# A change to a kernel

A Trainium2 kernel in raw Bass. Each change is traced through the code before it is run; then its result is given, and at the end why.

## The inputs

From the reference program:

~~~python
kernel_name = 'mk_conv_seq_d2_conv_nhwc128_r2_6e53fd'
~~~

The reference program's inputs, by name, type and shape:

~~~text
x: float32 [1, 256, 256, 64]
L0_conv_mask: float32 [1, 256, 256]
L0_conv_ln_w: float32 [64]
L0_conv_ln_b: float32 [64]
L0_conv_W_ap: float32 [64, 64]
L0_conv_b_ap: float32 [64]
L0_conv_W_ag: float32 [64, 64]
L0_conv_b_ag: float32 [64]
L0_conv_W_bp: float32 [64, 64]
L0_conv_b_bp: float32 [64]
L0_conv_W_bg: float32 [64, 64]
L0_conv_b_bg: float32 [64]
L0_conv_W_z: float32 [64, 64]
L0_conv_b_z: float32 [64]
L1_conv_ln1_w: float32 [64]
L1_conv_ln1_b: float32 [64]
L1_conv_left1: float32 [64, 64]
L1_conv_left2: float32 [64, 64]
L1_conv_right1: float32 [64, 64]
L1_conv_right2: float32 [64, 64]
L1_conv_ln2_w: float32 [64]
L1_conv_ln2_b: float32 [64]
L1_conv_out_w: float32 [64, 64]
L1_conv_gate: float32 [64, 64]
~~~

## The kernel

This version passes the check below. Parts that the changes do not touch are left out, as marked.

~~~python
from contextlib import ExitStack
import concourse.bass as bass
from concourse import mybir
F32 = mybir.dt.float32
BF16 = mybir.dt.bfloat16
ALU = mybir.AluOpType
ACT = mybir.ActivationFunctionType
P = 128
C = 64
N = 256
HALVES = N // P
EPS = 1e-5
ROOT_C = C ** 0.5
COLS = 8
STEPS = P // COLS
GRP = 16
GROUPS = P // GRP
CHUNKS = HALVES * GROUPS
CG = 8
GROUPS_C = C // CG
RING = 4
START = 4
def after(n):
    return START + 1 + n
QUADRANTS = [("z", 0, 0), ("z", 1, 0), ("z", 0, 1), ("z", 1, 1),
             ("x", 0, 0), ("x", 1, 0), ("x", 1, 1), ("x", 0, 1),
             ("p", 1, 1), ("p", 1, 0), ("p", 0, 0), ("p", 0, 1)]
X_BASE, P_BASE, M_END = 4 * STEPS, 8 * STEPS, 12 * STEPS
def step(m):
    kind, rh, ch = QUADRANTS[m // STEPS]
    return kind, rh, ch, COLS * (m % STEPS)
def chunk_of(k):
    gens = [(0, "rhs", "col", 0), (0, "lhs", "row", 0), (0, "lhs", "row", 1), (0, "rhs", "col", 1)]
    if k < 4 * CHUNKS:
        layer, op, kind, half = gens[k // CHUNKS]
        i = k % CHUNKS
    elif k < 6 * CHUNKS:
        layer, op, kind, half = 1, ("lhs", "rhs")[k % 2], "row", 1
        i = (k - 4 * CHUNKS) // 2
    else:
        layer, op, kind, half = 1, ("rhs", "lhs")[k // CHUNKS - 6], "row", 0
        i = k % CHUNKS
    return layer, op, kind, half, i % GROUPS, i // GROUPS
DIRECT = CHUNKS
K_END = 8 * CHUNKS
LOAD_OF = {}
for _k in range(DIRECT, K_END):
    if _k < 4 * CHUNKS:
        LOAD_OF[_k] = _k
    elif _k < 6 * CHUNKS:
# ... lines 51 to 53 left out
FIRST_OF = {}
LAST_OF = {_k: _k for _k in range(DIRECT)}
for _k in range(DIRECT, K_END):
    FIRST_OF.setdefault(LOAD_OF[_k], _k)
    LAST_OF[LOAD_OF[_k]] = _k
# ... lines 59 to 123 stand in the diff
    if MASK_FIRST <= t < MASK_TWO:
        return [t - MASK_FIRST]
    if MASK_TWO <= t < MASK_TWO + C // 8:
# ... lines 127 to 154 stand in the diff
            groups += 1
    return before
GROUPS_BEFORE = count_groups()
# ... lines 158 to 170 stand in the diff
def triangle_layers(nc, x, mask, ln_w, ln_b, W_ap, b_ap, W_ag, b_ag, W_bp, b_bp, W_bg, b_bg,
                    W_z, b_z, ln1_w, ln1_b, left1, left2, right1, right2, ln2_w, ln2_b, out_w,
                    gate, out):
    x3, out3 = x[0], out[0]
    xt_dram = [nc.dram_tensor(f"xt{n}", [HALVES, P, GROUPS, N, GRP], BF16).ap() for n in range(2)]
    xcol_dram = nc.dram_tensor("xcol", [HALVES, P, P, P], BF16).ap()
    x1_dram = nc.dram_tensor("x1", [N, N, C], F32).ap()
    spill_dram = [nc.dram_tensor(f"spill{n}", [P, HALVES, C, P], F32).ap() for n in range(2)]
    with ExitStack() as ctx:
        def sb(name, shape, dt=F32):
            return ctx.enter_context(nc.sbuf_tensor(name, shape, dt))
        def sem(name):
            return ctx.enter_context(nc.semaphore(name))
        operand = {"lhs": sb("lhs", [P, HALVES, C, P]), "rhs": sb("rhs", [P, HALVES, C, P])}
        quad = sb("quad", [P, P, C])
        chunk = sb("chunk", [P, 2, P * GRP], BF16)
# ... lines 187 to 193 left out
        xt = sb("xt", [P, 2, GROUPS, GRP, GRP], BF16)
# ... lines 195 to 198 left out
        stats = sb("stats", [P, 2, COLS, 3])
# ... lines 200 to 213 left out
        ps_t = ctx.enter_context(nc.psum_tensor("ps_t", [P, COLS // 2, P], F32))
        ps_w = ctx.enter_context(nc.psum_tensor("ps_w", [P, COLS, C], F32))
        ps_x = ctx.enter_context(nc.psum_tensor("ps_x", [P, 2, COLS, P], BF16))
        ps_g = [ps_x[:, n].bitcast(F32).rearrange("p t c -> p (t c)").rearrange(
            "p (t c) -> p t c", c=C) for n in range(2)]
        loaded = sem("loaded")
        zeroed = sem("zeroed")
        idents, basics = sem("idents"), sem("basics")
        prep_v, prep_pe = sem("prep_v"), sem("prep_pe")
        ready = sem("ready")
# ... lines 224 to 229 stand in the diff
        col_done = sem("col_done")
        col_stored = [sem(f"col_stored{n}") for n in range(4)]
        spilled = [[sem(f"spilled{n}{kh}") for kh in range(HALVES)] for n in range(2)]
        restored = [sem(f"restored{n}") for n in range(2)]
        stats_done, var_done, rooted = sem("stats_done"), sem("var_done"), sem("rooted")
        centred_v, centred_p = sem("centred_v"), sem("centred_p")
        normed, high_done, low_done = sem("normed"), sem("high_done"), sem("low_done")
        x_turned, xt_done = sem("x_turned"), sem("xt_done")
        projected, gated, made = sem("projected"), sem("gated"), sem("made")
        masked_p, masked_v = sem("masked_p"), sem("masked_v")
        contracted, quad_done = sem("contracted"), sem("quad_done")
        turned, turned_out = sem("turned"), sem("turned_out")
        mixed, added = sem("mixed"), sem("added")
        gate_mm, gate_sig, scaled, summed = (sem("gate_mm"), sem("gate_sig"), sem("scaled"),
                                             sem("summed"))
# ... lines 245 to 248 left out
        scratch = quad[:, :, :].rearrange("p j c -> p (j c)")
        at = [0]
        def temp(rows, width):
            at[0] += width
            assert at[0] <= 6144
            return scratch[0:rows, at[0] - width:at[0]]
        staged = [scratch[:, 6144 + 512 * n:6144 + 512 * (n + 1)].bitcast(BF16) for n in range(4)]
        sig_staged = [sig[:, n].rearrange("p c t -> p (c t)").bitcast(BF16) for n in range(2)]
        SIG_STAGED = 52
        def col_buffer(m):
            if m < 2 * STEPS:
                return chunk[:, (m // 2) % 2, P * COLS * (m % 2):P * COLS * (m % 2 + 1)]
# ... lines 261 to 266 stand in the diff
            (w_gate, gate, None, None, None, 1),
        ]
        raw = [temp(C, C if s[2] is None else 2 * C) for s in sets]
        scaled_w = [temp(C, C if s[2] is None else 2 * C) for s in sets]
        bias_row = [temp(1, 2 * C) if s[3] is not None else None for s in sets]
        norm_w = [temp(C, 1) for _ in range(2)]
        norm_b = [temp(C, 1) for _ in range(2)]
        fold = temp(C, P)
        put_bias = [temp(C, P) for _ in range(2)]
        bz = temp(P, C)
        bz_rest = [temp(P, C) for _ in range(2)]
        bz_part = [temp(P, C // 2).bitcast(BF16) for _ in range(3)]
# ... lines 279 to 282 left out
        def row(v):
            return v.rearrange("(a c) -> a c", a=1)
        loads = []
        for n, (dst, wg, wv, bg, bv, layer) in enumerate(sets):
# ... lines 287 to 302 left out
        def by_vector(columns):
            return columns.rearrange("p (j g r) -> p j g r", g=GROUPS, r=GRP)
        block = ctx.enter_context(nc.Block())
        @block.sync
        def _(sp):
            for s in x_stored:
                sp.sem_inc(s, 16)
            def load_x(m):
                kind, rh, ch, c0 = step(m)
                sp.wait_ge(*centred_by(m - RING))
                if m - RING >= X_BASE:
                    sp.wait_ge(x_stored[m % RING], 16 * ((m - RING - X_BASE) // RING + 2))
                if m == P_BASE:
                    for n in range(RING):
                        sp.wait_ge(x_stored[n], 16 * (4 * STEPS // RING + 1))
                src = x1_dram if kind == "p" else x3
                sp.dma_start(xin[:, m % RING], src[rh * P:(rh + 1) * P, ch * P + c0:ch * P + c0 + COLS, :]
# ... lines 320 to 340 stand in the diff
                if w == 0:
                    for b in range(2):
                        sp.wait_ge(xt_stored[b], 16 * 32)
                sp.wait_ge(gate_spread, after(w - 1))
                sp.dma_start(gchunk.rearrange("p (g j r) -> p g j r", g=GROUPS, r=GRP),
                             xt_dram[1][rh, :, :, ch * P + c0:ch * P + c0 + GRP, :]
                             ).then_inc(gchunk_landed, 16)
            def store_x(m):
                _, rh, ch, c0 = step(m)
                sp.wait_ge(added, after(m - X_BASE))
                sp.dma_start(x1_dram[rh * P:(rh + 1) * P, ch * P + c0:ch * P + c0 + COLS, :],
                             xin[:, m % RING]).then_inc(x_stored[m % RING], 16)
            def store_xt(m):
                kind, rh, ch, c0 = step(m)
                pair = m // 2
                sp.wait_ge(xt_done, after(m))
                sp.dma_start(xt_dram[kind == "x"][rh, :, :, ch * P + c0 - COLS:ch * P + c0 + COLS, :],
                             xt[:, pair % 2]).then_inc(xt_stored[pair % 2], 16)
            def store_cols(m):
                _, rh, _, c0 = step(m)
                sp.wait_ge(col_done, after(m))
# ... lines 362 to 364 left out
            def store_out(m):
                _, rh, ch, c0 = step(m)
                sp.wait_ge(summed, after(m - P_BASE))
                sp.dma_start(out3[rh * P:(rh + 1) * P, ch * P + c0:ch * P + c0 + COLS, :],
                             xin[:, m % RING]).then_inc(x_stored[m % RING], 16)
            def spill(layer, kh, part):
                if layer == 0:
                    if kh == 0:
                        sp.wait_ge(masked_p, 2 * C // 4 + C // 16 * (part + 1))
                    else:
                        sp.wait_ge(masked_v, 2 * (part + 1))
                else:
                    sp.wait_ge(made, after(2 * (NEEDS[4] - (0 if kh else CHUNKS)) - 1))
                cs = slice(C // 4 * part, C // 4 * (part + 1))
                sp.dma_start(spill_dram[layer][:, kh, cs, :],
                             operand["lhs" if layer == 0 else "rhs"][:, kh, cs, :]
                             ).then_inc(spilled[layer][kh], 16)
            def restore(layer, group):
                q = 2 if layer == 0 else 6
                if group == 0:
                    for kh in range(HALVES):
                        sp.wait_ge(spilled[layer][kh], 16 * 4)
                sp.wait_ge(contracted, after(GROUPS_C * q + group))
# ... lines 388 to 428 stand in the diff
                sp.wait_ge(x_stored[n], 16 * (1 + 8 * STEPS // RING))
        @block.gpsimd
        def _(pool):
            g = nc.gpsimd
# ... lines 433 to 435 left out
            for n in range(2):
                last = g.memset(w_out[n][:, :], 0.0)
            last.then_inc(zeroed, 1)
# ... lines 439 to 444 left out
            def mask_operand(n):
                kh, c = n // (C // 4) % 2, 4 * (n % (C // 4))
                op, table = ("rhs", mask_kj) if n < 2 * C // 4 else ("lhs", mask_ki)
                if n == 0:
                    pool.wait_ge(ready, 1)
                if c == 0:
                    pool.wait_ge(made, after(CHUNKS * (n // (C // 4) + 1) - 1))
                part = operand[op][:, kh, c:c + 4, :]
                g.tensor_tensor(part, part, table[:, kh, 0:P].unsqueeze(1).broadcast_to([P, 4, P]),
                                ALU.mult).then_inc(masked_p, 1)
            def root(m):
                pool.wait_ge(normed, after(m - 2))
                pool.wait_ge(var_done, after(m))
                g.tensor_tensor(rstd[:, m % 2], var[:, m % 2], minus_half[:, :], ALU.pow
                                ).then_inc(rooted, 1)
            def centre(m):
# ... lines 461 to 466 stand in the diff
                    pool.wait_ge(low_done, after(m - 2))
                src, lo = (quad[:, c0:c0 + COLS, :], 0) if kind == "p" else (xin[:, m % RING], 1)
                g.tensor_tensor(xc[:, h, :, lo:], src[:, :, lo:],
                                stats[:, h, :, 1:2].broadcast_to([P, COLS, C - lo]),
                                ALU.subtract).then_inc(centred_p, 1)
            def add_residual(m):
                pool.wait_ge(scaled, after(m - P_BASE))
                pool.wait_ge(x_landed[m % RING], 16 * (m // RING + 1))
# ... lines 475 to 491 stand in the diff
            for s in (high_done, xt_done, col_done, gated, quad_done, turned_out, gate_sig):
                act.sem_inc(s, START)
            act.wait_ge(idents, 3)
            def gates(h):
                s = h % 2
                act.wait_ge(projected, after(h))
                act.wait_ge(made, after(h - 2))
                if h in (64, 65):
                    act.wait_ge(col_stored[s], 16 * STEPS // 2)
                    act.wait_ge(col_stored[s + 2], 16 * STEPS // 2)
                v = banks[s][:, :, :].rearrange("p b (t c) -> p c (b t)", c=2 * C)
                a.activation(sig[:, s], v[:, 0:C, :], ACT.Sigmoid).then_inc(gated, 1)
            def high(m):
                h = m % 2
                act.wait_ge(normed, after(m))
# ... lines 507 to 509 left out
            def turn_out(m):
                o = m - X_BASE
                act.wait_ge(turned, after(o))
                act.wait_ge(mixed, after(o - 1))
                if m < P_BASE:
                    a.activation(opair[:, :, :], ps_t[:, :, :], ACT.Copy).then_inc(turned_out, 1)
                else:
                    a.activation(opair[:, :, :], ps_t[:, :, :], ACT.Identity, scale=ln2[:, 0:1],
                                 bias=ln2[:, 1:2]).then_inc(turned_out, 1)
            def xt_out(m):
                h, pair = m % 2, m // 2
                act.wait_ge(x_turned, after(m))
                if pair >= 2:
                    act.wait_ge(xt_stored[pair % 2], 16 * (pair // 2))
                a.activation(xt[:, pair % 2, :, COLS * h:COLS * (h + 1), :].rearrange("p g j r -> p j g r"),
                             ps_x[:, h].rearrange("p j (g r) -> p j g r", r=GRP), ACT.Copy
                             ).then_inc(xt_done, 1)
            def col_out(m):
                act.wait_ge(x_turned, after(m))
                if m < 2 * STEPS:
                    act.wait_ge(projected, after(m - 4))
                elif m < SIG_STAGED:
                    if m == 2 * STEPS:
                        act.wait_ge(ready, 1)
                    if m - 4 >= 2 * STEPS:
                        act.wait_ge(col_stored[m % 4], 16 * ((m - 4 - 2 * STEPS) // 4 + 1))
                else:
                    act.wait_ge(made, after(2 * NEEDS[0] - 1))
                    if m - 2 >= SIG_STAGED:
                        act.wait_ge(col_stored[(m - 2) % 4], 16 * ((m - 2 - 2 * STEPS) // 4 + 1))
                a.activation(col_buffer(m).rearrange("p (j r) -> p j r", r=P), ps_x[:, m % 2], ACT.Copy
                             ).then_inc(col_done, 1)
            def gate_out(m):
                n, h = m - P_BASE, m % 2
                act.wait_ge(gate_mm, after(n))
                act.wait_ge(summed, after(n - 2))
                if n < 2:
                    act.wait_ge(x_turned, after(P_BASE - 1))
                a.activation(gt[:, h], ps_g[h], ACT.Sigmoid).then_inc(gate_sig, 1)
            def fill_quadrant(e):
                q, n = e // GROUPS_C, e % GROUPS_C
                if e == 0:
                    for b in range(4):
                        act.wait_ge(col_stored[b], 16 * (SIG_STAGED - 2 * STEPS) // 4)
                if q > 4 and n == 0:
                    act.wait_ge(*centred_by(P_BASE + (q - 4) * STEPS - 1))
                    act.wait_ge(*centred_by(P_BASE + (q - 4) * STEPS - 2))
                act.wait_ge(contracted, after(e))
                a.activation(quad[:, :, n * CG:(n + 1) * CG],
# ... lines 559 to 584 stand in the diff
            for s in (stats_done, var_done, centred_v, normed, low_done, made, added, scaled,
                      gate_spread):
                dve.sem_inc(s, START)
            chain = [0]
# ... lines 589 to 597 left out
            def prepare():
# ... lines 599 to 602 left out
                for h in range(2):
                    last = v.tensor_scalar(fold[:, h * C + 1:(h + 1) * C], ident[0:C, 1:C], ROOT_C, None,
# ... lines 605 to 611 left out
                for n, s in enumerate(sets):
                    last = v.tensor_scalar(scaled_w[n], raw[n], norm_w[s[5]], None, ALU.mult)
# ... lines 614 to 621 left out
            def keep_prepared():
                dve.wait_ge(prep_pe, 1)
                for n, s in enumerate(sets):
                    w = C if s[2] is None else 2 * C
                    last = v.tensor_copy(s[0][:, 0, :], prep_ps[n][:, 0:w])
# ... lines 627 to 629 left out
                for n, s in enumerate(sets):
                    w = C if s[2] is None else 2 * C
                    last = v.tensor_tensor(s[0][:, 1, :], prep_ps[n][:, 0:w], s[0][:, 0, :],
                                           ALU.subtract)
                last.then_inc(ready, 1)
            def make(h):
                layer, op, kind, half, group, other = chunk_of(h // 2)
# ... lines 637 to 648 left out
                dst = operand[op][:, other, :, GRP * group + COLS * s:GRP * group + COLS * (s + 1)]
                ps = banks[s][:, :, :].rearrange("p b (t c) -> p c (b t)", c=2 * C)
                v.tensor_tensor(dst, ps[:, C:2 * C, :], sig[:, s], ALU.mult).then_inc(made, 1)
            def mask_group(q, group):
                op, low_kh, high_kh = VECTOR_MASKS[q]
                table, half = (mask_ki, P * (q == 1)) if op == "lhs" else (mask_kj, P)
# ... lines 655 to 658 left out
            def statistics(m):
                kind, _, _, c0 = step(m)
# ... lines 661 to 666 left out
                if kind == "p":
                    dve.wait_ge(quad_done, after(GROUPS_C * (5 + (m - P_BASE) // STEPS) - 1))
                for c in range(0, COLS, 2):
# ... lines 670 to 673 left out
                    last = v.bn_stats(stats[:, h, c:c + 2, :].rearrange("p a s -> p (a s)"),
                                      src.rearrange("p a c -> p c a"))
                last.then_inc(stats_done, 1)
            def variance(m):
# ... lines 678 to 680 left out
                v.tensor_tensor(var[:, h], stats[:, h, :, 2], c_eps[:, :], ALU.add).then_inc(var_done, 1)
            def add(m):
                dve.wait_ge(mixed, after(m - X_BASE))
                dve.wait_ge(x_landed[m % RING], 16 * (m // RING + 1))
                v.tensor_tensor(xin[:, m % RING], xin[:, m % RING], ps_w[:, :, :], ALU.add
                                ).then_inc(added, 1)
            def centre(m):
                kind, _, _, c0 = step(m)
                h = m % 2
                if m - 2 >= P_BASE:
                    dve.wait_ge(turned, after(m - X_BASE - 2))
# ... lines 692 to 698 left out
            def normalise(m):
                h, lo = m % 2, 0 if m >= P_BASE else 1
                dve.wait_ge(*centred_by(m))
                dve.wait_ge(rooted, after(m))
                v.tensor_tensor(xc[:, h, :, lo:], xc[:, h, :, lo:],
                                rstd[:, h].unsqueeze(2).broadcast_to([P, COLS, C - lo]),
                                ALU.mult).then_inc(normed, 1)
            def low(m):
                h = m % 2
                dve.wait_ge(high_done, after(m))
                v.tensor_tensor(split[:, h, :, 1, 1:], xc[:, h, :, 1:], split[:, h, :, 0, 1:],
                                ALU.subtract).then_inc(low_done, 1)
            def scale(m):
                n, h = m - P_BASE, m % 2
                dve.wait_ge(gate_sig, after(n))
                dve.wait_ge(mixed, after(m - X_BASE))
                v.tensor_tensor(gt[:, h], ps_w[:, :, :], gt[:, h], ALU.mult).then_inc(scaled, 1)
            def spread_gate(m):
                w = (m - P_BASE) // 2
                dve.wait_ge(gchunk_landed, 16 * (w + 1))
# ... lines 719 to 747 stand in the diff
                if t == 2:
                    prepare()
                if t == 3:
                    keep_prepared()
        @block.tensor
        def _(pe):
            mm = nc.tensor.matmul
            for s in (x_turned, projected, contracted, turned, mixed, gate_mm):
                pe.sem_inc(s, START)
            pe.wait_ge(basics, 1)
            def prepare():
# ... lines 759 to 761 left out
                for n, s in enumerate(sets):
                    w = C if s[2] is None else 2 * C
                    dst = prep_ps[n][:, 0:w]
                    mm(dst, fold, scaled_w[n], start=True, stop=False)
                    mm(dst, put_bias[s[5]], raw[n], start=False, stop=s[3] is None)
                    if s[3] is not None:
                        mm(dst, ident[0:1, :], bias_row[n], start=False, stop=True)
                for kh in range(HALVES):
                    for ih in range(HALVES):
                        last = nc.tensor.transpose(ps_t[:, 2 * kh + ih, :],
                                                   mask_kj[:, ih, kh * P:(kh + 1) * P], ident[:, :])
                last.then_inc(prep_pe, 1)
            def project(h):
                k, s = h // 2, h % 2
                layer, op, kind, half, group, other = chunk_of(k)
                if h == 0:
                    pe.wait_ge(ready, 1)
                if k < DIRECT:
                    pe.wait_ge(col_done, after(h))
# ... lines 781 to 788 stand in the diff
                w = (w_lhs if op == "lhs" else w_rhs)[layer]
                ps = banks[s][:, :, :].rearrange("p b (t c) -> p (b t) c", c=2 * C)
                for n in range(COLS):
                    vec = COLS * s + n
                    if kind == "row":
                        x_vec = buf.rearrange("p (j r) -> p j r", r=GRP)[:, :, vec]
                    else:
                        x_vec = buf.rearrange("p (j r) -> p j r", r=P)[:, vec, :]
                    mm(ps[:, n, :], x_vec, w[:, 0, :], start=True, stop=False)
                    last = mm(ps[:, n, :], x_vec, w[:, 1, :], start=False, stop=True)
                last.then_inc(projected, 1)
            def contract(q, u):
                e, part = GROUPS_C * q + u // 2, u % 2
                if u == 0:
                    pe.wait_ge(made, after(2 * NEEDS[q] - 1))
                if part == 0:
                    if q == 0:
                        pe.wait_ge(masked_p, POOL_MASKS)
                    if q in VECTOR_MASKS:
                        pe.wait_ge(masked_v, GROUPS_C * q + u // 2 + 1)
# ... lines 809 to 812 left out
                for n in range(CG // 2 * part, CG // 2 * (part + 1)):
                    c = u // 2 * CG + n
                    for kh in range(HALVES):
                        last = mm(bank[:, n], operand["lhs"][:, kh, c, :], operand["rhs"][:, kh, c, :],
                                  start=kh == 0, stop=kh == HALVES - 1)
                if part == 1:
                    last.then_inc(contracted, 1)
            def turn(m):
                o, c0 = m - X_BASE, step(m)[3]
                pe.wait_ge(turned_out, after(o - 1))
                if m < P_BASE:
                    pe.wait_ge(quad_done, after(GROUPS_C * (o // STEPS + 1) - 1))
                    src = quad[:, c0:c0 + COLS, :].rearrange("p (a b) c -> p a (b c)", b=2)
                else:
                    pe.wait_ge(normed, after(m))
                    src = xc[:, m % 2].rearrange("p (a b) c -> p a (b c)", b=2)
                for n in range(COLS // 2):
                    last = nc.tensor.transpose(ps_t[:, n, :], src[:, n, :], ident[:, :])
                last.then_inc(turned, 1)
            def mix(m):
                o = m - X_BASE
                pe.wait_ge(turned_out, after(o))
                pe.wait_ge(added, after(min(o - 1, 4 * STEPS - 1)))
                if m < P_BASE:
                    layer = 0
                    mm(ps_w[:, :, :], ones_b[:, :],
                       bz_rows[:, :].unsqueeze(1).broadcast_to([P, COLS, C]), start=True, stop=True)
                else:
                    layer = 1
                    pe.wait_ge(scaled, after(m - P_BASE - 1))
                for n in range(COLS // 2):
                    last = mm(ps_w[:, 2 * n:2 * n + 2, :], opair[:, n, :], w_out[layer][:, :],
                              start=layer == 1, stop=True,
                              skip_group_check=layer == 0)
                last.then_inc(mixed, 1)
            def turn_x(m):
                h = m % 2
                pe.wait_ge(low_done, after(m))
                pe.wait_ge(xt_done, after(m - 2))
                pe.wait_ge(col_done, after(min(m - 2, X_BASE - 1)))
                for n in range(COLS):
                    last = nc.tensor.transpose(ps_x[:, h, n, :],
                                               split[:, h, n].rearrange("p a c -> p (a c)"),
                                               ident_b[:, :])
                last.then_inc(x_turned, 1)
            def gate_product(m):
                n, h = m - P_BASE, m % 2
                if n < 2:
                    pe.wait_ge(xt_done, after(P_BASE - 1))
                pe.wait_ge(gate_spread, after(n // 2))
                pe.wait_ge(gate_sig, after(n - 2))
                for c in range(COLS):
                    x_vec = gspread[(n // 2) % 2].rearrange("p (j r) -> p j r", r=P)[:, COLS * h + c, :]
                    mm(ps_g[h][:, c, :], x_vec, w_gate[:, 0, :], start=True, stop=False)
# ... lines 867 to 896 stand in the diff
        'L0_conv_W_ag', 'L0_conv_b_ag', 'L0_conv_W_bp', 'L0_conv_b_bp', 'L0_conv_W_bg',
        'L0_conv_b_bg', 'L0_conv_W_z', 'L0_conv_b_z', 'L1_conv_ln1_w', 'L1_conv_ln1_b',
        'L1_conv_left1', 'L1_conv_left2', 'L1_conv_right1', 'L1_conv_right2', 'L1_conv_ln2_w',
        'L1_conv_ln2_b', 'L1_conv_out_w', 'L1_conv_gate']
_OUTS = [((1, 256, 256, 64), 'float32')]
def kernel(**inputs):
# ... lines 903 to 908 left out
    for name in _INS:
        a = _np.ascontiguousarray(inputs[name])
        arrays[f"in_{name}_dram"] = a
        args.append(nc.dram_tensor(f"in_{name}_dram", a.shape, _mybir.dt.from_np(a.dtype), kind="ExternalInput").ap())
    for i, (shape, dtype) in enumerate(_OUTS):
        dt = _mybir.dt.from_np(_np.dtype(dtype))
        args.append(nc.dram_tensor(f"out_{i}_dram", shape, dt, kind="ExternalOutput").ap())
# ... lines 916 to 919 left out
~~~

## The check

Each version is built for the chip and then run in the instruction-level simulator with its race detector on. The run must end, and the outputs must be finite and agree with the reference within bounds. A version can fail by a data race, a semaphore race, a deadlock, NaN or inf, wrong values, a read of memory that it has not written, or a refusal by the build. The simulator fills memory that was never written with NaN and refuses most reads of bytes that still belong to an earlier tile.

## Change 1, to the kernel above

~~~diff
--- before.py
+++ after.py
@@ -59,65 +59,89 @@
 NEEDS = [2 * CHUNKS, 3 * CHUNKS, 4 * CHUNKS, 4 * CHUNKS, 6 * CHUNKS, 7 * CHUNKS, 8 * CHUNKS, 8 * CHUNKS]
 RESTORED = {3: "lhs", 7: "rhs"}
 UNITS = 2 * GROUPS_C
+Z_LAGS = dict(load=-2, stats=0, variance=0, root=0, centre=1, norm=1, high=1, low=2, turn_x=2, xt=3,
+              col=2, store=4, project=2, gates=3, make=4)
+X_LAGS = dict(turn=0, turn_out=0, mix=1, load=1, add=2, keep=3, stats=3, variance=3, root=3, centre=4,
+              norm=4, high=4, low=5, turn_x=6, xt=6, store=7, project=0, gates=0, make=1)
+P_LAGS = dict(stats=0, variance=0, root=0, centre=0, norm=1, turn=2, turn_out=2, mix=3, spread=0,
+              gate=2, gate_out=3, scale=3, load=3, residual=4, store=5, project=0, gates=0, make=0)
+LAGS = {
+    "z": Z_LAGS,
+    "z in contraction": Z_LAGS,
+    "second half": dict(Z_LAGS, project=0, gates=0, make=1),
+    "x with chunks": X_LAGS,
+    "x alone": dict(X_LAGS, load=0, add=1, keep=2, stats=2, variance=2, root=2, centre=3, norm=3,
+                    turn_x=6, xt=6, low=4),
+    "x every other tick": dict(X_LAGS, stats=4, variance=4, root=4, centre=5, norm=5, high=5, low=6,
+                               turn_x=7, xt=7, store=8),
+    "p with chunks": P_LAGS,
+    "p alone": dict(P_LAGS, variance=1, root=1, centre=1, norm=2, scale=4, load=4, residual=5, store=6),
+}
 def schedule():
     ticks = []
-    def tick(m=None, halves=(), unit=None, spill=None):
-        ticks.append((m, tuple(halves), unit, spill))
-    lag = 5
-    for t in range(53):
-        tick(t if t < 52 else None, [t - lag] if t >= lag else [])
+    def tick(phase, m=None, halves=(), unit=None, spill=None):
+        ticks.append((phase, m, tuple(halves), unit, spill))
+    def contraction(q, steps={}, spills={}):
+        tick("gap")
+        for u in range(UNITS):
+            tick("z in contraction", steps.get(u), unit=(q, u), spill=spills.get(u))
+    for m in range(3 * STEPS):
+        tick("z", m, [m])
+    for m in range(3 * STEPS, Z_LATE):
+        tick("z", m)
     for i in range(8):
-        tick(None, [48 + 2 * i, 49 + 2 * i], spill=(0, 0, i // 2) if i % 2 else None)
-    for u in range(UNITS):
-        tick(52 + u if u < 12 else None, unit=(0, u), spill=(0, 1, u // 4) if u % 4 == 3 else None)
+        tick("second half", None, [48 + 2 * i, 49 + 2 * i], spill=(0, 0, i // 2 - 1) if i in (3, 5, 7) else None)
+    contraction(0, {u: Z_LATE + u for u in range(4 * STEPS - Z_LATE)},
+                {0: (0, 0, 3), 3: (0, 1, 0), 7: (0, 1, 1), 11: (0, 1, 2), 15: (0, 1, 3)})
     for n in range(STEPS):
-        tick(X_BASE + n, [64 + 2 * n, 65 + 2 * n])
-    for u in range(UNITS):
-        tick(unit=(1, u))
+        tick("x with chunks", X_BASE + n, [64 + 2 * n, 65 + 2 * n])
+    contraction(1)
     for n in range(STEPS):
-        tick(X_BASE + STEPS + n, [96 + 2 * n, 97 + 2 * n])
-    for u in range(UNITS):
-        tick(unit=(2, u))
+        tick("x with chunks", X_BASE + STEPS + n, [96 + 2 * n, 97 + 2 * n])
+    contraction(2)
     for n in range(STEPS):
-        tick(X_BASE + 2 * STEPS + n)
-    for u in range(UNITS):
-        tick(unit=(3, u))
+        tick("x alone", X_BASE + 2 * STEPS + n)
+    contraction(3)
     for n in range(2 * STEPS):
-        tick(X_BASE + 3 * STEPS + n // 2 if n % 2 == 0 else None, [128 + 2 * n, 129 + 2 * n],
-             spill=(1, 0, (n - 20) // 3) if n in (20, 23, 26, 29) else None)
-    for u in range(UNITS):
-        tick(unit=(4, u), spill=(1, 1, u // 2) if u < 8 and u % 2 == 0 else None)
+        tick("x every other tick", X_BASE + 3 * STEPS + n // 2 if n % 2 == 0 else None,
+             [128 + 2 * n, 129 + 2 * n], spill=(1, 0, (n - 20) // 3) if n in (20, 23, 26, 29) else None)
+    contraction(4, {}, {2 * n: (1, 1, n) for n in range(4)})
     for n in range(STEPS):
-        tick(P_BASE + n, [192 + 2 * n, 193 + 2 * n])
-    for u in range(UNITS):
-        tick(unit=(5, u))
+        tick("p with chunks", P_BASE + n, [192 + 2 * n, 193 + 2 * n])
+    contraction(5)
     for n in range(STEPS):
-        tick(P_BASE + STEPS + n, [224 + 2 * n, 225 + 2 * n])
-    for u in range(UNITS):
-        tick(unit=(6, u))
+        tick("p with chunks", P_BASE + STEPS + n, [224 + 2 * n, 225 + 2 * n])
+    contraction(6)
     for n in range(STEPS):
-        tick(P_BASE + 2 * STEPS + n)
-    for u in range(UNITS):
-        tick(unit=(7, u))
+        tick("p alone", P_BASE + 2 * STEPS + n)
+    contraction(7)
     for n in range(STEPS):
-        tick(P_BASE + 3 * STEPS + n)
-    for _ in range(6):
-        tick()
+        tick("p alone", P_BASE + 3 * STEPS + n)
+    for _ in range(8):
+        tick("end")
     return ticks
+Z_EARLY, Z_LATE = 22, 52
 TICKS = schedule()
 T_END = len(TICKS)
-def step_at(t):
-    return TICKS[t][0] if 0 <= t < T_END else None
-def halves_at(t):
-    return TICKS[t][1] if 0 <= t < T_END else ()
-def first_half(t):
-    return halves_at(t)[0] if len(halves_at(t)) == 2 else None
-def second_half(t):
-    return halves_at(t)[-1] if halves_at(t) else None
-def products_at(t):
-    alone = [h for h in halves_at(t - 1) if len(halves_at(t - 1)) == 1]
-    both = halves_at(t) if len(halves_at(t)) == 2 else ()
-    return alone + list(both[:1]) if both else [], list(both[1:]) if both else alone
+def due_stages():
+    steps, halves, of_half = {}, {}, {}
+    for t, (phase, m, hs, _, _) in enumerate(TICKS):
+        for stage, lag in LAGS.get(phase, {}).items():
+            if stage in ("project", "gates", "make"):
+                for h in hs:
+                    halves.setdefault((stage, t + lag), []).append(h)
+                    of_half[(stage, h)] = t + lag
+            elif m is not None:
+                steps.setdefault((stage, t + lag), []).append(m)
+                of_half[(stage, "step", m)] = t + lag
+    return steps, halves, of_half
+DUE_STEPS, DUE_HALVES, TICK_OF = due_stages()
+def due(stage, t, kinds="zxp"):
+    return [m for m in DUE_STEPS.get((stage, t), []) if step(m)[0] in kinds]
+def due_halves(stage, t):
+    return DUE_HALVES.get((stage, t), [])
+def unit_at(t):
+    return TICKS[t][3] if 0 <= t < T_END else None
 POOL_MASKS = 3 * C // 4
 MASK_FIRST, MASK_TWO = 22, 54
 def pool_masks_at(t):
@@ -127,28 +151,29 @@
         return [2 * C // 4 + 2 * (t - MASK_TWO), 2 * C // 4 + 2 * (t - MASK_TWO) + 1]
     return []
 VECTOR_MASKS = {0: ("lhs", 1, 2), 1: ("lhs", 0, 2), 2: ("rhs", 0, 2)}
-LAGS = {
-    "z": dict(stats=0, centre=0, norm=0, high=1, low=1, turn_x=1, xt=2),
-    "x with chunks": dict(stats=0, centre=0, norm=0, high=1, low=1, turn_x=2, xt=3),
-    "x alone": dict(stats=0, centre=0, norm=1, high=2, low=2, turn_x=2, xt=3),
-    "x every other tick": dict(stats=0, centre=0, norm=1, high=2, low=2, turn_x=3, xt=4),
-    "p with chunks": dict(stats=0, centre=0, norm=0, turn=2, gate=2, scale=3, spread=1, add=3),
-    "p alone": dict(stats=0, centre=0, norm=0, turn=1, gate=1, scale=2, spread=0, add=2),
-}
-PHASES = ["z"] * 4 + ["x with chunks"] * 2 + ["x alone", "x every other tick"] + ["p with chunks"] * 2 + ["p alone"] * 2
-def due_steps():
-    due = {}
-    for t, (m, _, _, _) in enumerate(TICKS):
-        if m is not None:
-            for stage, lag in LAGS[PHASES[m // STEPS]].items():
-                due.setdefault((stage, t + lag), []).append(m)
-    return due
-DUE = due_steps()
-def due(stage, t):
-    return DUE.get((stage, t), [])
+EARLY = range(DIRECT + GROUPS, DIRECT + GROUPS + 6)
+def ring_before(n):
+    return n - 8 if n in (DIRECT + 14, DIRECT + 15) else n - 2
+def ring_uses(n):
+    return (n - DIRECT) // 2 + 1 - (3 if n >= DIRECT + 14 else 0)
+def load_tick(n):
+    layer, _, kind, half, group, other = chunk_of(FIRST_OF[n])
+    last = 2 * STEPS + STEPS - 1 if n in EARLY else 0
+    if kind == "row":
+        last = STEPS * (QUADRANTS.index(("z" if layer == 0 else "x", half, other)) + 1) - 1
+    else:
+        last = X_BASE - 1
+    stored = TICK_OF[("store", "step", last)]
+    if n in EARLY:
+        return stored
+    free = TICK_OF[("project", 2 * LAST_OF[ring_before(n)] + 1)]
+    return max(stored, free)
+LOADS_AT = {}
+for _n in sorted(FIRST_OF):
+    LOADS_AT.setdefault(load_tick(_n), []).append(_n)
 def count_groups():
     groups, before = 0, {}
-    for _, halves, unit, _ in TICKS:
+    for _, _, halves, unit, _ in TICKS:
         for h in halves:
             before[h] = groups
         if unit and unit[1] % 2:
@@ -158,13 +183,7 @@
 def first_after_contraction(h):
     return GROUPS_BEFORE[h] != GROUPS_BEFORE.get(h - 2, 0)
 def centre_on_pool(m):
-    kind = step(m)[0]
-    quadrant = m // STEPS
-    if kind == "z":
-        return m >= 52 and m % 2 == 0
-    if kind == "x":
-        return quadrant == 7 or (quadrant == 6 and m % 2 == 0)
-    return quadrant < 10 and m % 2 == 0
+    return m < Z_EARLY or Z_LATE <= m < P_BASE
 CENTRED = []
 for _m in range(M_END):
     CENTRED.append(sum(centre_on_pool(n) == centre_on_pool(_m) for n in range(_m + 1)))
@@ -224,6 +243,7 @@
         x_landed = [sem(f"x_landed{n}") for n in range(RING)]
         x_stored = [sem(f"x_stored{n}") for n in range(RING)]
         chunk_landed = [sem(f"chunk_landed{n}") for n in range(2)]
+        early_landed = [sem(f"early_landed{n}") for n in range(len(EARLY))]
         gchunk_landed = sem("gchunk_landed")
         gate_spread = sem("gate_spread")
         xt_stored = [sem(f"xt_stored{n}") for n in range(2)]
@@ -261,6 +281,7 @@
             if m < SIG_STAGED:
                 return staged[m % 4]
             return sig_staged[m % 2]
+        early = [scratch[:, 1024 * n:1024 * (n + 1)].bitcast(BF16) for n in range(len(EARLY))]
         sets = [
             (w_lhs[0], W_ag, W_ap, b_ag, b_ap, 0), (w_rhs[0], W_bg, W_bp, b_bg, b_bp, 0),
             (w_lhs[1], right1, right2, None, None, 1), (w_rhs[1], left1, left2, None, None, 1),
@@ -320,21 +341,25 @@
                              ).then_inc(x_landed[m % RING], 16)
             def load_chunk(n):
                 layer, _, kind, half, group, other = chunk_of(FIRST_OF[n])
-                sp.wait_ge(projected, after(2 * LAST_OF[n - 2] + 1))
-                dst = chunk[:, n % 2]
+                if n in EARLY:
+                    sp.wait_ge(ready, 1)
+                    dst, landed = early[n - EARLY[0]], early_landed[n - EARLY[0]]
+                else:
+                    sp.wait_ge(projected, after(2 * LAST_OF[ring_before(n)] + 1))
+                    dst, landed = chunk[:, n % 2], chunk_landed[n % 2]
                 if kind == "row":
                     quadrant = QUADRANTS.index(("z" if layer == 0 else "x", half, other))
                     for b in range(2):
                         sp.wait_ge(xt_stored[b], 16 * 4 * (quadrant + 1))
                     sp.dma_start(dst.rearrange("p (g j r) -> p g j r", g=1, r=GRP),
                                  xt_dram[layer][half, :, group:group + 1, other * P:(other + 1) * P, :]
-                                 ).then_inc(chunk_landed[n % 2], 16)
+                                 ).then_inc(landed, 16)
                 else:
                     for b in range(4):
                         sp.wait_ge(col_stored[b], 16 * STEPS // 2)
                     sp.dma_start(dst.rearrange("p (j r) -> p j r", r=P),
                                  xcol_dram[other, :, GRP * group:GRP * (group + 1), :]
-                                 ).then_inc(chunk_landed[n % 2], 16)
+                                 ).then_inc(landed, 16)
             def load_gate(m):
                 _, rh, ch, c0 = step(m)
                 w = (m - P_BASE) // 2
@@ -388,41 +413,34 @@
                 cs = slice(CG * group, CG * (group + 1))
                 sp.dma_start(operand["lhs" if layer == 0 else "rhs"][:, :, cs, :],
                              spill_dram[layer][:, :, cs, :]).then_inc(restored[layer], 16)
-            AHEAD = 2
-            for t in range(AHEAD):
-                load_x(step_at(t))
+            for m in range(2):
+                load_x(m)
             for dst, src in loads:
                 sp.dma_start(dst, src).then_inc(loaded, 16)
             sp.wait_ge(zeroed, 1)
             for dst, src in loads_diag:
                 sp.dma_start(dst, src).then_inc(loaded, 16)
-            chunks_loaded = DIRECT
             for t in range(T_END):
-                for m in due("spread", t + 1):
-                    if m % 2 == 0:
-                        load_gate(m)
-                m = step_at(t + AHEAD)
-                if m is not None and m < P_BASE:
-                    load_x(m)
-                m = step_at(t - 1)
-                if m is not None and X_BASE <= m < P_BASE:
+                for m in due("load", t):
+                    if m >= 2:
+                        load_x(m)
+                for m in due("keep", t):
                     store_x(m)
-                for m in due("xt", t - 1):
+                for m in due("store", t, "zx"):
                     if m % 2:
                         store_xt(m)
                     if 2 * STEPS <= m < X_BASE:
                         store_cols(m)
-                for m in due("add", t - 1):
+                for m in due("store", t, "p"):
                     store_out(m)
-                for m in due("add", t + 1):
-                    load_x(m)
-                ahead = [h // 2 for n in range(AHEAD + 1) for h in halves_at(t + n)]
-                while chunks_loaded in FIRST_OF and FIRST_OF[chunks_loaded] in ahead:
-                    load_chunk(chunks_loaded)
-                    chunks_loaded += 1
-                if TICKS[t][3]:
-                    spill(*TICKS[t][3])
-                unit = TICKS[t][2]
+                for m in due("spread", t + 2):
+                    if m % 2 == 0:
+                        load_gate(m)
+                for n in LOADS_AT.get(t, []):
+                    load_chunk(n)
+                if TICKS[t][4]:
+                    spill(*TICKS[t][4])
+                unit = unit_at(t)
                 if unit and unit[0] in (2, 6) and unit[1] % 2:
                     restore(0 if unit[0] == 2 else 1, unit[1] // 2)
             for n in range(RING):
@@ -461,6 +479,7 @@
                 kind, _, _, c0 = step(m)
                 h = m % 2
                 pool.wait_ge(stats_done, after(m))
+                pool.wait_ge(normed, after(m - 1))
                 if m - 2 >= P_BASE:
                     pool.wait_ge(turned, after(m - X_BASE - 2))
                 else:
@@ -475,17 +494,17 @@
                 g.tensor_tensor(xin[:, m % RING], xin[:, m % RING], gt[:, m % 2], ALU.add
                                 ).then_inc(summed, 1)
             for t in range(T_END):
-                for n in pool_masks_at(t):
-                    if step_at(t) is not None:
-                        pool.wait_ge(normed, after(step_at(t) - 1))
-                    mask_operand(n)
-                for m in due("stats", t):
-                    root(m)
                 for m in due("centre", t):
                     if centre_on_pool(m):
                         centre(m)
-                for m in due("add", t):
+                for m in due("residual", t):
                     add_residual(m)
+                for n in pool_masks_at(t):
+                    if t < Z_LATE:
+                        pool.wait_ge(normed, after(t - 2))
+                    mask_operand(n)
+                for m in due("root", t):
+                    root(m)
         @block.scalar
         def _(act):
             a = nc.scalar
@@ -559,26 +578,21 @@
                              banks[n % 2][:, :, :].rearrange("p b (c j) -> p j (b c)", j=P),
                              ACT.Copy).then_inc(quad_done, 1)
             for t in range(T_END):
-                m = step_at(t)
-                if m is not None and X_BASE <= m < P_BASE:
-                    turn_out(m)
-                for m in due("turn", t):
-                    turn_out(m)
-                if first_half(t) is not None:
-                    gates(first_half(t))
+                for m in due("xt", t):
+                    xt_out(m)
+                for m in due("gate_out", t):
+                    gate_out(m)
+                unit = unit_at(t - 1)
+                if unit and unit[1] % 2:
+                    fill_quadrant(GROUPS_C * unit[0] + unit[1] // 2)
+                for h in due_halves("gates", t):
+                    gates(h)
+                for m in due("col", t):
+                    col_out(m)
                 for m in due("high", t):
                     high(m)
-                for m in due("xt", t):
-                    xt_out(m)
-                    if m < X_BASE:
-                        col_out(m)
-                for m in due("gate", t):
-                    gate_out(m)
-                if second_half(t) is not None:
-                    gates(second_half(t))
-                unit = TICKS[t][2]
-                if unit and unit[1] % 2:
-                    fill_quadrant(GROUPS_C * unit[0] + unit[1] // 2)
+                for m in due("turn_out", t):
+                    turn_out(m)
         @block.vector
         def _(dve):
             v = nc.vector
@@ -719,29 +733,31 @@
                 dve.wait_ge(gate_mm, after(2 * w - 3))
                 v.tensor_copy(by_vector(gspread[w % 2]), by_group(gchunk)).then_inc(gate_spread, 1)
             for t in range(T_END):
-                unit = TICKS[t][2]
-                before, between = products_at(t)
+                unit = unit_at(t - 1)
                 if unit and unit[0] in VECTOR_MASKS and unit[1] < GROUPS_C:
                     mask_group(unit[0], unit[1])
-                for h in before:
+                halves = due_halves("make", t)
+                for h in halves[:-1]:
                     make(h)
-                m = step_at(t)
-                if m is not None and X_BASE <= m < P_BASE:
-                    add(m)
                 for m in due("stats", t):
                     statistics(m)
+                for h in halves[-1:]:
+                    make(h)
+                for m in due("variance", t):
                     variance(m)
                 for m in due("scale", t):
                     scale(m)
-                for h in between:
-                    make(h)
-                for m in due("low", t):
-                    low(m)
+                for m in due("norm", t, "p"):
+                    normalise(m)
                 for m in due("centre", t):
                     if not centre_on_pool(m):
                         centre(m)
-                for m in due("norm", t):
+                for m in due("add", t):
+                    add(m)
+                for m in due("norm", t, "zx"):
                     normalise(m)
+                for m in due("low", t):
+                    low(m)
                 for m in due("spread", t):
                     if m % 2 == 0:
                         spread_gate(m)
@@ -781,8 +797,12 @@
                     buf = chunk[:, k % 2]
                 else:
                     n = LOAD_OF[k]
-                    pe.wait_ge(chunk_landed[n % 2], 16 * ((n - DIRECT) // 2 + 1))
-                    buf = chunk[:, n % 2]
+                    if n in EARLY:
+                        pe.wait_ge(early_landed[n - EARLY[0]], 16)
+                        buf = early[n - EARLY[0]]
+                    else:
+                        pe.wait_ge(chunk_landed[n % 2], 16 * ring_uses(n))
+                        buf = chunk[:, n % 2]
                 pe.wait_ge(made, after(h - 2))
                 if first_after_contraction(h):
                     pe.wait_ge(quad_done, after(GROUPS_BEFORE[h] - 2 + s))
@@ -867,30 +887,18 @@
                     last = mm(ps_g[h][:, c, :], x_vec, w_gate[:, 1, :], start=False, stop=True)
                 last.then_inc(gate_mm, 1)
             for t in range(T_END):
-                m = step_at(t)
-                residual = m if m is not None and X_BASE <= m < P_BASE else None
-                unit = TICKS[t][2]
-                first = first_half(t) is not None and t > 0 and TICKS[t - 1][2] is not None
-                if unit:
-                    contract(*unit)
-                if first:
-                    project(first_half(t))
-                if residual is not None:
-                    turn(residual)
+                for m in due("turn_x", t):
+                    turn_x(m)
+                for m in due("gate", t):
+                    gate_product(m)
+                if unit_at(t):
+                    contract(*unit_at(t))
+                for h in due_halves("project", t):
+                    project(h)
+                for m in due("mix", t):
+                    mix(m)
                 for m in due("turn", t):
                     turn(m)
-                if first_half(t) is not None and not first:
-                    project(first_half(t))
-                if residual is not None:
-                    mix(residual)
-                for m in due("gate", t):
-                    gate_product(m)
-                if second_half(t) is not None:
-                    project(second_half(t))
-                for m in due("turn", t):
-                    mix(m)
-                for m in due("turn_x", t):
-                    turn_x(m)
                 if t == 2:
                     prepare()
 _INS = ['x', 'L0_conv_mask', 'L0_conv_ln_w', 'L0_conv_ln_b', 'L0_conv_W_ap', 'L0_conv_b_ap',
~~~

### Trace

1. Inventory of the diff, in order.
- Schedule: `LAGS` is rekeyed by phase, `tick` gains a phase, and `project`, `gates` and `make` become lagged stages. `first_half`, `second_half` and `products_at` go, `due` is redefined, and `due_halves` and `unit_at` come in.
- `EARLY`, `ring_before`, `ring_uses`, `load_tick` and `LOADS_AT` are new, and `centre_on_pool` changes.
- Six semaphores `early_landed` and six buffers `early` in `scratch` (`quad`) are new.
- `load_chunk` gets an early branch, and the sync loop is reordered.
- Pool `centre` gains a wait on `normed`, and the Pool loop is reordered with new mask waits.
- The scalar, vector and tensor loops are reordered. `project` reads `early` or the ring.
- The preparation calls, `if t == 2: prepare()` on tensor and vector and `if t == 3: keep_prepared()` on vector, stay at the ends of their loop bodies.

2. The tick table for the first trips. `for m in range(3 * STEPS): tick("z", m, [m])` gives tick 0 step 0 and half 0, tick 1 step 1 and half 1, up to tick 47. `Z_LAGS` has `stats=0`, `root=0`, `centre=1`, `norm=1`, `high=1`, `low=2`, `turn_x=2`, `col=2`, `project=2`, `gates=3`, `make=4`. So `due_halves("project", 2)` is `[0]`. The old schedule put half 0 at tick 5 through `lag = 5`.

3. Early buffers: do they fit, and who owned the bytes? `early[n]` covers fp32 columns 1024n to 1024n+1023, so six end at 6144. `staged` starts at 6144 and `temp` asserts at most 6144. No overlap with `staged`. The overlap with the raw weights is guarded by `sp.wait_ge(ready, 1)`, which comes after the copies in `keep_prepared`. Each buffer holds 2048 bf16, equal to `P * GRP`.

4. Ring counts. DIRECT is 16, so EARLY is 24 to 29. Loads 16 to 23 give each slot uses 1 to 4. For n = 30, `ring_uses` is 14//2+1-3 = 5, and for n = 32 it is 16//2+1-3 = 6. `ring_before(30)` is 22 and `ring_before(31)` is 23, both the last ring users of their slots. For n = 32 the predecessor is 30. The semaphore counts agree with the loads.

5. Do the early loads see stored data? Chunks 24 to 29 are layer 0, row, half 0, other 1, so the quadrant index is 2 and `xt_stored[b]` must reach 192. Step 47 stores at tick 47+4 = 51, and `store_xt` precedes the `LOADS_AT` loop in that tick. Use is at ticks 52 to 57, halves 48 to 59. `fill_quadrant(0)` overwrites `quad` only after `contracted`, which follows those products on the tensor queue; the Trainium skill's page on TensorE says matmuls start and complete in program order. This closes.

6. Tensor queue at the start, walked literally.
- Tick 0: nothing is due (`turn_x` and `project` have lag 2), and `unit_at(0)` is None.
- Tick 1: nothing.
- Tick 2: `turn_x(0)`, then `for h in due_halves("project", t): project(h)` with h = 0. After those, `mix` and `turn` are empty, and only then `if t == 2: prepare()`.

Question: what does `project(0)` wait on? Its code says `if h == 0: pe.wait_ge(ready, 1)`.

7. Who raises `ready`? The printed increment is `last.then_inc(ready, 1)` at the end of the vector engine's `keep_prepared`. It follows `dve.wait_ge(prep_pe, 1)` and the copies from `prep_ps`. `ready` is in neither START list: the vector list holds `stats_done, var_done, centred_v, normed, low_done, made, added, scaled, gate_spread`, and the others are completion semaphores. `prep_pe` is raised by `last.then_inc(prep_pe, 1)` in the tensor engine's `prepare`, which stands behind `project(0)` in the same instruction stream.

8. Can another order rescue it? The tensor stream is in program order across a semaphore wait, and `prepare` is issued only after the wait on `ready`. The chain is: `project(0)` waits for `ready`, `ready` waits for `keep_prepared`, that waits for `prep_pe`, and `prep_pe` waits for `prepare` behind `project(0)`. This is a closed cycle, independent of timing. Before the change half 0 was projected at tick 5, three ticks after `prepare`; moving `project` to lag 2 put it in front.

9. Is the wait reached at all? `turn_x(0)` needs `low_done` for step 0: pool `centre(0)` at tick 1, vector `normalise(0)` at tick 1, scalar `high(0)` at tick 1, vector `low(0)` at tick 2. None of their printed waits needs `ready`. Vector `prepare` at tick 2 comes after `low(0)`. If anything stops `turn_x(0)` earlier, the run hangs anyway. Lines 599 to 629 of the preparation are partly left out; every printed consumer waits for `ready` at 1, and the weight copies it protects come after `prep_pe`, so a second raise there would not be sensible.

10. Remaining places, briefly. Steady state around tick t: pool `centre(t-1)` needs `normed(t-2)` from vector tick t-1; `root(t)` follows and needs `var_done(t)`, from vector tick t before its `normalise(t-1)`. No circle appears.
- Contraction 0: the gap is tick 60 and unit 0 is tick 61. Unit 0 waits `masked_v` at 1, raised by vector at the start of tick 62, whose tick 61 depends on no later tensor work.
- Pool masks 32 to 47 run at ticks 54 to 61, and spill part 3 of kh 0 at tick 61 needs 48, reached in that tick.

These hold, but they come after the stall.

11. Weighing. The ring and early-buffer bookkeeping is consistent on the printed lines. The one certain fault is the cycle in steps 6 to 8: on every schedule the tensor engine waits for `ready` at `project(0)` while `prepare`, which must run first, sits behind it. Nothing reaches the outputs before that. The forecast is a deadlock.

Verdict before the run: it deadlocks (chance of passing: 3 in 100).

### Result

The version deadlocked.

~~~text
DeadlockException: Deadlock detected!
simulate(): machine quiescent with 18 timeline(s) still parked — deadlock:
  core 0 I-101: parked on SemWait { wait: SyncWait { sync_type: semaphore, id: 147, ant_name: Some("xt_done"), wait_mode: sem_ge_imm, wait_value: Some(6), wait_reg: None }, receive_overhead_ns: 0 }
  core 0 I-1643: parked on SemWait { wait: SyncWait { sync_type: semaphore, id: 139, ant_name: Some("var_done"), wait_mode: sem_ge_imm, wait_value: Some(9), wait_reg: None }, receive_overhead_ns: 35 }
  core 0 I-2877: parked on SemWait { wait: SyncWait { sync_type: semaphore, id: 148, ant_name: Some("projected"), wait_mode: sem_ge_imm, wait_value: Some(5), wait_reg: None }, receive_overhead_ns: 4 }
  core 0 I-5415: parked on SemWait { wait: SyncWait { sync_type: semaphore, id: 105, ant_name: Some("prep_pe"), wait_mode: sem_ge_imm, wait_value: Some(1), wait_reg: None }, receive_overhead_ns: 7 }
[cut]
~~~

## Why change 1 failed

Another version passed the same check. Against the failing version:

~~~diff
--- before.py
+++ after.py
@@ -899,7 +899,7 @@
                     mix(m)
                 for m in due("turn", t):
                     turn(m)
-                if t == 2:
+                if t == 1:
                     prepare()
 _INS = ['x', 'L0_conv_mask', 'L0_conv_ln_w', 'L0_conv_ln_b', 'L0_conv_W_ap', 'L0_conv_b_ap',
         'L0_conv_W_ag', 'L0_conv_b_ag', 'L0_conv_W_bp', 'L0_conv_b_bp', 'L0_conv_W_bg',
~~~

The message shows the vector engine's I-5415 parked on `prep_pe` at 1, which is `dve.wait_ge(prep_pe, 1)` in `keep_prepared`. Only the tensor engine's `prepare` raises `prep_pe`. In the failing version `prepare` stands at the end of tick 2, behind `for h in due_halves("project", t): project(h)`. `Z_LAGS` has `project=2` and tick 0 carries half 0, so tick 2 issues `project(0)`, whose `if h == 0: pe.wait_ge(ready, 1)` comes first. `ready` is raised by `last.then_inc(ready, 1)` at the end of `keep_prepared`. Each side waits for the other. The tensor engine's own parked line is cut, but `projected` at 5 places it. In the scalar engine's tick 3 that wait, in `gates(0)`, follows `xt_out(0)`, which waits for `turn_x(0)`; the tensor engine had therefore passed `turn_x(0)`, and `project(0)` is next in its tick 2.

The rest follows: `projected` at 5 is `gates(0)`, `var_done` at 9 is `root(4)` at tick 4, which the vector engine never reaches, and `xt_done` at 6 is `store_xt(1)`.

The same placement stood in the kernel before the change; there `lag = 5` put half 0 at tick 5, after `prepare`. The repair, `if t == 1:`, issues `prepare` ahead of `project(0)` and cures the cycle. The rule comes from the code: one engine's stream cannot pass its own wait. A chip would hang too, since the Trainium skill's page on debugging hangs names an unsatisfiable set of semaphore waits as a cause; not run.

The trace in hindsight. The forecast was right, and by the true cause. Steps 6 to 8 decided it: `project(0)` at tick 2 ahead of `prepare`, with `ready` behind `prep_pe`. One small miscount is in step 7, "`ready` is in neither START list": three START lists are printed, in the scalar, vector and tensor blocks, and none holds `ready`. Step 9 leaned on left-out lines of the preparation and of `high`. The parked `prep_pe` wait settles that the vector engine reached `keep_prepared`, and `projected` at 5, a wait that follows `xt_out(0)` on the scalar engine, shows that `turn_x(0)` did not stop the run earlier. Step 10 concerns later ticks, which this run does not test; the repaired version passed with those lines unchanged.

To carry over. When a rescheduling moves a stage to an earlier tick, check one-time setup calls pinned to a fixed tick on the same engine: the setup must be issued ahead of the first wait that its own result satisfies.
